# A change to a kernel

A Trainium2 kernel in raw Bass. Each change is traced through the code before it is run; then its result is given, and at the end why.

## The inputs

The reference program's inputs, by name, type and shape:

~~~text
r_user_rep: float32 [512, 512]
r_indices: int32 [512, 50]
L0_rec_item_embeddings: float32 [12500, 512]
L0_rec_W_fuse: float32 [1024, 512]
L0_rec_b_fuse: float32 [512]
L0_rec_W_proj: float32 [512, 12500]
L0_rec_b_proj: float32 [12500]
~~~

## The kernel

This version passes the check below. Parts that the changes do not touch are left out, as marked.

~~~python
from contextlib import ExitStack
import concourse.bass as bass
from concourse import mybir
P = 128
F32 = mybir.dt.float32
F32R = mybir.dt.float32r
I32 = mybir.dt.int32
ALU = mybir.AluOpType
ACT = mybir.ActivationFunctionType
AX_X = mybir.AxisListType.X
TILES = 4
HK = 4
CHUNK = 500
RESIDENT = 7
ROUNDS = 9
UNITS = 7
SLOTS = (11, 11, 17, 17)
LISTING = 2
LISTED = 7
SORTED = 24
RING = 9
USES = tuple(n + (t < LISTING) for t, n in enumerate(SLOTS))
START = tuple(sum(USES[:t]) for t in range(TILES))
HOME_AT = (2, 2, 2, 2)
LAPS_AT = (8, 8, 7, 7)
DVE_FIRST = 7
PE_FIRST = SLOTS[0] - DVE_FIRST
PE_LAST = 0
AHEAD = 5
TURN_EVERY = RESIDENT + 1
HOME_AFTER = (0, 7, 6, 6)
FAR = 1024.0
OUT_SLOTS = 3
BIAS_AT = (4, 5, 6, 7, 0, 1, 2)
COPIED = 3 * RESIDENT + 3
LO_ROW = 32
def retrieval_scores(nc, user_t_in, indices, table, w_fuse, b_fuse, last_item, w_proj, b_proj, out):
    H, B = user_t_in.shape
    K = indices.shape[1] // TILES
    V = table.shape[0]
    CHUNKS = V // CHUNK
    LAST = V - 1
    COLUMNS = SORTED + K
    assert B == TILES * P and H == HK * P and V % CHUNK == 0 and CHUNKS == RESIDENT + 2 * ROUNDS
    assert max(SLOTS) + 2 < SORTED < K and AHEAD + 2 * (RESIDENT - 1) == SLOTS[-1] and SLOTS[0] + 2 + LISTED <= SORTED
    user_dram = user_t_in.rearrange("(k p) n -> k p n", p=P)
    wf_dram = w_fuse.rearrange("(s k p) n -> s p k n", s=2, p=P)
    bp_dram = b_proj.rearrange("(a v) -> a v", a=1)
    out_dram = out.rearrange("(t p) v -> t p v", p=P)
    out_pairs = out.rearrange("(q s p) v -> s p q v", q=2, s=2, p=P)
    with ExitStack() as ctx:
        def sb(name, shape, dt=F32):
            return ctx.enter_context(nc.sbuf_tensor(name, shape, dt))
        def sem(name):
            return ctx.enter_context(nc.semaphore(name))
# ... lines 56 to 89 left out
        with ExitStack() as first:
            def fb(name, shape, dt=F32):
                return first.enter_context(nc.sbuf_tensor(name, shape, dt))
# ... lines 93 to 96 left out
            total = fb("total", [P, H])
            last_rows = fb("last_rows", [P, H])
            wf_ret = fb("wf_ret", [P, HK, H])
            ret_t = fb("ret_t", [P, HK, P])
        part_out = sb("part_out", [P, 2, 2, CHUNK])
        odd_sum = sb("odd_sum", [P, 2, CHUNK])
        first_bias = sb("first_bias", [P, 2, CHUNK])
        s_hi = sb("s_hi", [P, 2, 4, 2, P], F32R)
        s_lo = sb("s_lo", [P, 2, 4, 2, P], F32R)
        f_sum = sb("f_sum", [P, 2, HK * P])
        s_sum = sb("s_sum", [P, 4, 2 * P])
        t_sums = sb("t_sums", [P, 2, 2, CHUNK])
        kept_sums = [f_sum[:, :, 0:CHUNK], odd_sum[:, :, :]]
        pair_bias = [[t[:, j, 0:CHUNK] for j in range(2)] for t in (
            first_bias, s_sum[:, :, :].rearrange("p (a b) n -> p a (b n)", a=2))]
        late_bias = part_out[:, :, :, :].rearrange("p a b n -> p (a b) n")
        pair_out = [part_out[:, 0, :, :], part_out[:, 1, :, :], out_sb[:, 0:2, :]]
        pairs_ps = [ctx.enter_context(nc.psum_tensor(f"pair{i}", [P, 2, 512], F32)) for i in range(4)]
        banks = [pairs_ps[i // 2][:, i % 2, :] for i in range(8)]
        idx = out_sb[:, 0, 0:TILES * K].bitcast(I32)
        key = out_sb[:, 0, TILES * K:2 * TILES * K]
        flags = out_sb[:, 1, 0:TILES * K]
        bias_rows = total[:, 0:CHUNK]
        bias_split = f_lo[:, TILES - 1, :, :].rearrange("p k n -> p (k n)")[:, 0:CHUNK]
        bias_pick = f_hi[:, TILES - 1, 0, 0:RESIDENT]
        kept = [ret_t[:, k, :] for k in range(HK)] + [out_sb[:, 2, j * P:(j + 1) * P] for j in range(2)]
        places = out_sb[:, 2, 2 * P:3 * P]
        scratch = part_out[:, :, :, :].rearrange("p a b n -> p (a b n)")
        spots = scratch[:, 0:LISTING * LISTED * P].rearrange("p (t j m) -> p t j m", t=LISTING, j=LISTED)
        later = scratch[:, (LISTING * LISTED) * P:(LISTING * LISTED + 1) * P]
        places_i = ring[:, RING - 1, 0:P].bitcast(I32)
# ... lines 128 to 185 left out
        projected = sem("projected")
        evacuated = sem("evacuated")
        copied = sem("copied")
        seeded = sem("seeded")
# ... lines 190 to 199 left out
        a_done = sem("a_done")
# ... lines 201 to 205 left out
        sum_kept = sem("sum_kept")
        late_bias_landed = sem("late_bias_landed")
# ... lines 208 to 211 left out
        def raw_of(c):
            return c % 4
        def raw_uses(c):
            return c // 4 + 1
        def chunk_unit(of, c, k):
            if c == 0:
                return (w0_hi, w0_lo)[of][:, k:k + 2, :]
            return (w_hi, w_lo)[of][:, 2 * (c - 1) + k // 2, :, :]
        def chunk_rows(of, c, k):
            if c == 0:
                return (w0_hi, w0_lo)[of][:, k, :]
            return (w_hi, w_lo)[of][:, 2 * (c - 1) + k // 2, k % 2, :]
        def pair_chunk(i, j):
            return RESIDENT + 2 * i + j
        def pair_raw(i, j):
            return (3 - j) if i % 2 else (1 - j)
        def b_block(i, k, j):
            return raws[pair_raw(i, j)][:, 2 * k:2 * k + 2, :]
        def unit_place(i, u):
            return (2 * (RESIDENT - 1) + UNITS * (i % 2) + u) % (2 * UNITS)
        def unit(of, i, u):
            return (w_hi, w_lo)[of][:, unit_place(i, u), :, :]
        B11, T2, B21, T3, T1, T4, B22 = range(UNITS)
        LAST_GROUP = TILES * RESIDENT - 1
        def unit_source(i, u):
            return {B11: b_block(i, 0, 0), B21: b_block(i, 1, 0), B22: b_block(i, 1, 1), T3: b_block(i, 0, 1),
                    T1: t_sums[:, 0, :, :], T2: t_sums[:, 1, :, :], T4: t_sums[:, 1, :, :]}[u]
        def units_made(i, u):
            return UNITS * i + u + 1
        def pair_loads(i):
            return i // 2 + 1
        def static(t):
            return SLOTS[t] + 1
        def place(t, i):
            return (START[t] + i) % RING
        def slot_uses(t, i):
            return (START[t] + i) // RING + 1
        def last_add(t):
            return SLOTS[t] - 1 - PE_LAST if t == 1 else SLOTS[t] - 1
        def adds_done(t, i):
            return (DVE_FIRST if t else 0) + sum(last_add(u) + 1 for u in range(1, t)) + i + 1
        def turn_bank(t):
            return wide_ps[(TURN_EVERY * t - 1) % 3] if t else first_ps
        def group_bank(t, c):
            if group_of(t, c) == LAST_GROUP:
                return wide_ps[1]
            return wide_ps[(TURN_EVERY * t + c) % 3]
        def group_of(t, c):
            return RESIDENT * t + c
        def wait_evacuated(engine, g):
            if g < COPIED:
                engine.wait_ge(copied, g + 1)
            else:
                engine.wait_ge(evacuated, g - COPIED + 1)
        block = ctx.enter_context(nc.Block())
        @block.sync
        def _(sp):
            def load_chunk(c):
                for h in range(2):
                    if c >= 4:
                        sp.wait_ge(lo_ready, 2 * (c - 4) + h + 1)
                    sp.dma_start(raws[raw_of(c)][:, 2 * h:2 * h + 2, :], w_proj[c, :, 2 * h:2 * h + 2, :])\
                      .then_inc(w_landed[raw_of(c)][h], 16)
            def load_bias(c):
                sp.dma_start(bias[:, BIAS_AT[c]:BIAS_AT[c] + 1, 0:CHUNK],
                             bp_dram[:, c * CHUNK:(c + 1) * CHUNK].unsqueeze(1).to_broadcast([P, 1, CHUNK]))\
                  .then_inc(bias_landed[c], 16)
            def store(t, c):
                g = group_of(t, c)
                wait_evacuated(sp, g)
                sp.dma_start(out_dram[t, :, c * CHUNK:(c + 1) * CHUNK], out_sb[:, g % OUT_SLOTS, :])\
                  .then_inc(out_stored[g % OUT_SLOTS], 16)
            sp.dma_start(idx[:, 0:K], indices[:, 0:K]).then_inc(first_idx_landed, 16)
            for k in range(HK):
                sp.dma_start(wf_user[:, k, :], wf_dram[0, :, k, :]).then_inc(wf_user_landed[k], 16)
                if k == 0:
                    sp.dma_start(idx[:, K:TILES * K], indices[:, K:TILES * K]).then_inc(idx_landed, 16)
            sp.dma_start(last_rows[:], last_item.to_broadcast([P, H])).then_inc(last_landed, 16)
            load_chunk(0)
            sp.wait_ge(total_zeroed, 1)
# ... lines 292 to 303 left out
            for c in range(RESIDENT):
                if BIAS_AT[c] >= HK:
                    sp.wait_ge(lo_ready, 2 * 4)
                    load_bias(c)
            for c in range(RESIDENT):
                if BIAS_AT[c] < HK:
                    sp.wait_ge(lo_ready, 2 * RESIDENT)
                    load_bias(c)
            def load_block(i, k, j):
                sp.dma_start(b_block(i, k, j), w_proj[pair_chunk(i, j), :, 2 * k:2 * k + 2, :])\
                  .then_inc(pair_landed[pair_raw(i, j)][k], 16)
            def load_pair(i):
                for j in range(2):
                    for k in range(2):
                        load_block(i, k, j)
            def load_pair_bias(i):
                for j in range(2):
                    c = pair_chunk(i, j)
                    sp.dma_start(pair_bias[i % 2][j].unsqueeze(1),
                                 bp_dram[:, c * CHUNK:(c + 1) * CHUNK].unsqueeze(1).to_broadcast([P, 1, CHUNK]))\
                      .then_inc(pair_bias_landed[i % 2][j], 16)
            def store_pair(i, n):
                e = 4 * i + n
                half, j = ((0, 0), (1, 1), (1, 0), (0, 1))[n]
                c = pair_chunk(i, j)
                sp.wait_ge(pair_evacuated, e + 1)
                sp.dma_start(out_pairs[half, :, :, c * CHUNK:(c + 1) * CHUNK], pair_out[e % OUT_SLOTS])\
                  .then_inc(pair_stored[e % OUT_SLOTS], 16)
            for c in range(RESIDENT):
                store(1, c)
            for k in range(2):
                load_block(0, k, 0)
            for c in range(RESIDENT):
                store(2, c)
                if c == 2:
                    for k in range(2):
                        load_block(0, k, 1)
            sp.wait_ge(seeded, COPIED - RESIDENT)
            for j in range(2):
                load_block(1, 0, j)
            sp.wait_ge(projected, group_of(TILES - 1, 0) + 1)
            sp.dma_start(part_out[:, :, :, :].rearrange("p a b n -> p (a b n)").unsqueeze(1),
                         bp_dram[:, 3 * CHUNK:RESIDENT * CHUNK].unsqueeze(1).to_broadcast([P, 1, 4 * CHUNK]))\
              .then_inc(late_bias_landed, 16)
            load_pair_bias(0)
            for j in range(2):
                load_block(1, 1, 1 - j)
            for c in range(RESIDENT):
                store(3, c)
            sp.wait_ge(s_lo_ready, 2)
            load_pair_bias(1)
            for i in range(ROUNDS):
                if i + 2 < ROUNDS:
                    sp.wait_ge(unit_lo, units_made(i, B22))
                    load_pair(i + 2)
                if i:
                    store_pair(i - 1, 2)
                    if i + 1 < ROUNDS and i > 0:
                        load_pair_bias(i + 1)
                    store_pair(i - 1, 3)
                store_pair(i, 0)
                store_pair(i, 1)
            store_pair(ROUNDS - 1, 2)
            for q in range(2):
                sp.wait_ge(last_evacuated, q + 1)
# ... lines 369 to 376 left out
        def _(pool):
# ... lines 378 to 385 left out
            def gather(to, column, **how):
                return nc.gpsimd.indirect_dma_start(
                    out=to, out_offset=None, in_=table,
                    in_offset=bass.IndirectOffsetOnAxis(ap=column, axis=0), **how)
            def place_free(t, i):
# ... lines 391 to 394 left out
                j = q - START[u]
                if u == 0 and j == SLOTS[0]:
                    pool.wait_ge(ret_turned, 1)
                elif u == 0 and j >= DVE_FIRST:
                    pool.wait_ge(slot_summed, j - DVE_FIRST + 1)
                elif j > last_add(u):
                    pool.wait_ge(late_summed, j - last_add(u))
                else:
                    pool.wait_ge(added, adds_done(u, j))
            def gather_home(t):
                if t:
                    pool.wait_ge(home_added, t)
                gather(home[:], rows[:, t, 0:1]).then_inc(home_landed[t], 16)
            def more_laps(t):
                if t == 0:
                    pool.wait_ge(laps_ready, 1)
                pool.wait_ge(rest_ready, t + 1)
                laps = pool.value_load(laps_i[0:1, t:t + 1], min_val=2, max_val=COLUMNS - SLOTS[t])
                with pool.Fori(1, laps) as lap:
                    pool.wait_ge(lap_row_set[t], lap)
                    pool.wait_ge(home_landed[t], lap * 16)
                    pool.sem_inc(lap_ready, 1)
                    gather(home[:], lap_row[:, t:t + 1], compute_op=ALU.add).then_inc(home_landed[t], 16)
# ... lines 418 to 434 left out
        def _(act):
            for k in range(HK):
                act.dma_start(user_t[:, k, :], user_dram[k]).then_inc(user_landed[k], 16)
            def split_hi(c, halves=(0, 1)):
                for h in halves:
                    act.wait_ge(w_landed[raw_of(c)][h], 16 * raw_uses(c))
                    nc.scalar.copy(chunk_unit(0, c, 2 * h), raws[raw_of(c)][:, 2 * h:2 * h + 2, :])\
                      .then_inc(hi_ready, 1)
            def keep(i):
                nc.scalar.activation(kept[i], ident[:], ACT.Copy, scale=mask[:, 0, DVE_FIRST + i + 1:DVE_FIRST + i + 2])\
                  .then_inc(kept_ready, 1)
            def mean(t):
                act.wait_ge(ret_turned, t + 1)
                if t:
                    act.wait_ge(fused, HK * t)
                for k in range(HK):
                    nc.scalar.mul(ret_t[:, k, :], turn_bank(t)[:, k * P:(k + 1) * P], 1.0 / K).then_inc(ret_ready, 1)
            def fused_hi(t, parts=range(HK)):
                for n in parts:
                    act.wait_ge(fused, HK * t + n + 1)
                    nc.scalar.activation(f_hi[:, t, n, :], fused_ps[n][:, t * P:(t + 1) * P], ACT.Identity,
                                         bias=bf_col[:, n:n + 1]).then_inc(f_hi_ready, 1)
            def keep_last(j):
                act.wait_ge(mask_ready, 2)
                act.wait_ge(fused, HK)
                nc.scalar.activation(ret_t[:, j, :], ident[:], ACT.Copy,
                                     scale=mask[:, 1, last_add(1) + j + 2:last_add(1) + j + 3]).then_inc(kept_ready, 1)
            def copy_out(t, c):
                g = group_of(t, c)
                act.wait_ge(projected, g + 1)
                if g >= OUT_SLOTS:
                    act.wait_ge(out_stored[g % OUT_SLOTS], 16 * (g // OUT_SLOTS))
                nc.scalar.copy(out_sb[:, g % OUT_SLOTS, :], group_bank(t, c)[:, 0:CHUNK]).then_inc(copied, 1)
            def store_first(c):
                act.wait_ge(copied, c + 1)
                act.dma_start(out_dram[0, :, c * CHUNK:(c + 1) * CHUNK], out_sb[:, c % OUT_SLOTS, :])\
                  .then_inc(out_stored[c % OUT_SLOTS], 16)
            def seed(t, c):
                act.wait_ge(bias_landed[c], 16)
                if c == 2:
                    act.wait_ge(ret_ready, HK * (t + 1))
                else:
                    act.wait_ge(copied, group_of(t, c - 3) + 1 if c > 2 else group_of(t - 1, RESIDENT - 2 + c) + 1)
                nc.scalar.copy(group_bank(t, c)[:, 0:CHUNK], bias[:, BIAS_AT[c], 0:CHUNK]).then_inc(seeded, 1)
            act.wait_ge(ident_ready, 1)
            act.wait_ge(mask_ready, 1)
# ... lines 481 to 497 left out
            for c in range(RESIDENT):
# ... lines 499 to 506 left out
                elif c in (0, 1):
                    split_hi(4, (c,))
                elif c in (3, 4):
                    split_hi(6, (c - 3,))
            seed(1, 0)
            fused_hi(1, (0, 1))
            seed(1, 1)
            fused_hi(1, (2, 3))
            seed(1, 2)
            for c in range(RESIDENT - 3):
                copy_out(1, c)
                seed(1, c + 3)
            copy_out(1, RESIDENT - 3)
            copy_out(1, RESIDENT - 2)
            seed(2, 0)
            mean(2)
            copy_out(1, RESIDENT - 1)
            fused_hi(2, (0, 1))
            seed(2, 1)
            fused_hi(2, (2, 3))
            seed(2, 2)
            for c in range(RESIDENT - 3):
                copy_out(2, c)
                seed(2, c + 3)
            copy_out(2, RESIDENT - 3)
            def s_hi_of(q):
                act.wait_ge(s_summed, q + 1)
                nc.scalar.copy(s_hi[:, q, :, :, :].rearrange("p a k n -> p (a k n)"),
                               s_sum[:, :, :].rearrange("p a n -> p (a n)")).then_inc(s_hi_ready, 1)
            def unit_hi_of(i, u):
                if u in (B11, B21):
                    act.wait_ge(pair_landed[pair_raw(i, 0)][u == B21], 16 * pair_loads(i))
                elif u == B22:
                    act.wait_ge(pair_landed[pair_raw(i, 1)][1], 16 * pair_loads(i))
                else:
                    act.wait_ge(t_summed, 4 * i + {T1: 1, T2: 2, T3: 3, T4: 4}[u])
                if i < 2:
                    if unit_place(i, u) < 2 * (RESIDENT - 1):
                        act.wait_ge(projected, group_of(TILES - 1, 1 + unit_place(i, u) // 2) + 1)
                elif u in (B21,):
                    act.wait_ge(c_done, i - 1)
                elif u in (T1, B22):
                    act.wait_ge(b_done, 2 * (i - 2) + (1 if u == T1 else 2))
                else:
                    act.wait_ge(a_done, 4 * (i - 2) + {B11: 1, T2: 2, T3: 3, T4: 4}[u])
                nc.scalar.copy(unit(0, i, u), unit_source(i, u)).then_inc(unit_hi, 1)
            def keep_sum(i, n):
                act.wait_ge(a_done, 4 * i + n + 1)
                if n == 1 and i:
                    act.wait_ge(pair_evacuated, 4 * (i - 1) + 4)
                elif n == 2:
                    act.wait_ge(pair_evacuated, 4 * i + 1)
                elif n == 0 and i:
                    act.wait_ge(pair_evacuated, 4 * (i - 1) + 2)
                nc.scalar.copy(kept_sums[n % 2], a_ps[i % 2][:, :, 0:CHUNK]).then_inc(sum_kept, 1)
            def seed_b(i):
                act.wait_ge(pair_bias_landed[i % 2][1], 16 * (i // 2 + 1))
                if i:
                    act.wait_ge(pair_evacuated, 4 * (i - 1) + 4)
                else:
                    act.wait_ge(f_ready, HK * TILES)
                nc.scalar.copy(b_ps[:, :, 0:CHUNK], pair_bias[i % 2][1].unsqueeze(1).to_broadcast([P, 2, CHUNK]))\
                  .then_inc(b_seeded, 1)
            def seed_c(i):
                act.wait_ge(pair_bias_landed[i % 2][0], 16 * (i // 2 + 1))
                if i:
                    act.wait_ge(pair_evacuated, 4 * (i - 1) + 1)
                else:
                    act.wait_ge(f_ready, HK * TILES)
                nc.scalar.copy(c_ps[:, :, 0:CHUNK], pair_bias[i % 2][0].unsqueeze(1).to_broadcast([P, 2, CHUNK]))\
                  .then_inc(c_seeded, 1)
            unit_hi_of(0, B11)
            copy_out(2, RESIDENT - 2)
            seed(3, 0)
            mean(3)
            copy_out(2, RESIDENT - 1)
            fused_hi(3, (0, 1))
            seed(3, 1)
            fused_hi(3, (2, 3))
            seed(3, 2)
            s_hi_of(0)
            copy_out(3, 0)
            s_hi_of(1)
            copy_out(3, 1)
            unit_hi_of(0, T2)
            copy_out(3, 2)
            unit_hi_of(0, B21)
            unit_hi_of(0, T3)
            seed_b(0)
            seed_c(0)
            for u in (T1, T4, B22):
                unit_hi_of(0, u)
            keep_sum(0, 0)
            unit_hi_of(1, B11)
            keep_sum(0, 1)
            unit_hi_of(1, T2)
            for i in range(ROUNDS):
                more = i + 1 < ROUNDS
                if i:
                    if more:
                        unit_hi_of(i + 1, B11)
                        unit_hi_of(i + 1, T2)
                    keep_sum(i, 0)
                if more:
                    unit_hi_of(i + 1, B21)
                    unit_hi_of(i + 1, T3)
                if i:
                    keep_sum(i, 1)
                    seed_b(i)
                if more:
                    unit_hi_of(i + 1, T1)
                    unit_hi_of(i + 1, T4)
                keep_sum(i, 2)
                if more:
                    seed_c(i + 1)
                    unit_hi_of(i + 1, B22)
        @block.vector
        def _(dve):
            steps = [0]
            def then(instruction):
                steps[0] += 1
                instruction.then_inc(dve_step, 1)
                dve.wait_ge(dve_step, steps[0])
            def keys(a, b):
                here, raw = key[:, a:b], idx[:, a:b]
                then(nc.vector.tensor_scalar(here, raw, 0.0, float(V), ALU.is_lt, ALU.mult))
                then(nc.vector.scalar_tensor_tensor(here, raw, float(LAST), here, ALU.min, ALU.add))
                then(nc.vector.tensor_scalar(here, here, 0.0, -1.0, ALU.max, ALU.mult))
            def number():
                dve.wait_ge(numbered, 1)
                then(nc.vector.tensor_copy(places, places_i))
                dve.wait_ge(numbered, 2)
                then(nc.vector.tensor_copy(listing[:, :, :, 1].rearrange("p t j -> p (t j)"),
                                           list_row[:, 0:1].to_broadcast([P, LISTING * LISTED])))
                nc.vector.tensor_scalar(ones[:], token, 0.0, None, ALU.is_gt).then_inc(places_ready, 1)
                nc.vector.tensor_scalar(later, places, token, None, ALU.is_gt).then_inc(places_ready, 1)
            def key_of(t):
                return key[:, t * K:(t + 1) * K] if t < LISTING else rows[:, t, SORTED:COLUMNS].bitcast(F32)
# ... lines 645 to 670 left out
            def count():
                then(nc.vector.tensor_scalar(flags, key[:], -float(LAST), None, ALU.is_gt))
                then(nc.vector.tensor_reduce(n_inner[:], flags.rearrange("p (t k) -> p t k", k=K), AX_X, ALU.add))
                nc.vector.tensor_scalar(extras[:], n_inner[:, 0:LISTING], -float(static(0) + 1), 0.0, ALU.add, ALU.max)\
                  .then_inc(counted, 1)
                then(nc.vector.tensor_copy(rows[:, LISTING:TILES, SORTED:COLUMNS].bitcast(F32),
                                           key[:, LISTING * K:TILES * K].rearrange("p (t k) -> p t k", k=K)))
# ... lines 678 to 697 left out
            def count_left():
                then(nc.vector.tensor_tensor(taken[:, 1, :], n_inner[:], most[:], ALU.min))
                then(nc.vector.tensor_scalar(taken[:, 0, :], n_inner[:], 1.0, None, ALU.max))
                for a, b in ((0, LISTING), (LISTING, TILES)):
                    m = nc.vector.scalar_tensor_tensor(taken[:, 1, a:b], taken[:, 1, a:b], float(static(a)),
                                                       taken[:, 0, a:b], ALU.max, ALU.subtract)
                then(m)
                nc.vector.scalar_tensor_tensor(n_left[:], taken[:, 1, :], float(K), most[:], ALU.add, ALU.subtract)\
                  .then_inc(n_left_ready, 1)
                dve.wait_ge(n_left_ready, 1)
                dve.wait_ge(last_landed, 16)
            def list_spots(t):
                then(nc.vector.scalar_tensor_tensor(spot[:, t, :], places[:, 0:LISTED], offset[:, t:t + 1],
                                                    mask[:, t, static(t) + 1:static(t) + 1 + LISTED], ALU.add, ALU.mult))
                nc.vector.tensor_tensor(spots[:, t, :, :], places.unsqueeze(1).to_broadcast([P, LISTED, P]),
                                        spot[:, t, :].unsqueeze(2).to_broadcast([P, LISTED, P]), ALU.is_equal)\
                  .then_inc(spots_ready, 1)
            def list_rows(t):
                dve.wait_ge(packed, t + 1)
                nc.vector.tensor_scalar(list_row[:, t:t + 1], list_ps[:, 2 * t:2 * t + 1], -1.0, float(LAST),
                                        ALU.mult, ALU.add).then_inc(listed, 1)
                then(nc.vector.tensor_copy(list_token[:, t:t + 1], list_ps[:, 2 * t + 1:2 * t + 2]))
            def list_taken(t):
                if t:
                    dve.wait_ge(fused, HK)
                nc.vector.tensor_scalar(ret_t[:, PE_LAST, :] if t else kept[PE_FIRST], places, list_token[:, t:t + 1],
                                        None, ALU.is_equal).then_inc(list_kept, 1)
            def add(t, i):
                here = ring[:, place(t, i), :]
                dve.wait_ge(slot_landed[place(t, i)], 16 * slot_uses(t, i))
                if t == 0 and i == 0:
                    nc.vector.tensor_scalar(total_ps[:], here, mask[:, 0, 1:2], None, ALU.mult).then_inc(added, 1)
                    return
                if i == 0:
                    dve.wait_ge(last_added, t + 1)
                elif t and i == HOME_AFTER[t] + 1:
                    dve.wait_ge(home_added, t + 1)
                else:
                    dve.wait_ge(added, adds_done(t, i - 1))
                if i == last_add(t):
                    dve.wait_ge(ret_turned, t)
                nc.vector.scalar_tensor_tensor(total[:] if i == last_add(t) else total_ps[:], here,
                                               mask[:, t, i + 1:i + 2], total_ps[:], ALU.mult, ALU.add).then_inc(added, 1)
            def add_last(t):
                share = n_left[:, t:t + 1]
                if t == 0:
                    dve.wait_ge(added, adds_done(0, DVE_FIRST - 1))
                    nc.vector.scalar_tensor_tensor(total_ps[:], last_rows[:], share, total_ps[:], ALU.mult, ALU.add)\
                      .then_inc(last_added, 1)
                    return
                if t == 1:
                    dve.wait_ge(home_added, 1)
                else:
                    dve.wait_ge(added, adds_done(t - 1, last_add(t - 1)))
                nc.vector.tensor_scalar(total_ps[:], last_rows[:], share, None, ALU.mult).then_inc(last_added, 1)
            def add_home(t):
                if t == 0:
# ... lines 755 to 766 left out
            def split_lo(c, halves=(0, 1)):
                for h in halves:
                    dve.wait_ge(hi_ready, 2 * c + h + 1)
                    raw, hi, lo = raws[raw_of(c)], chunk_unit(0, c, 2 * h), chunk_unit(1, c, 2 * h)
                    for k in range(2):
                        m = nc.vector.tensor_tensor(lo[:, k, :], raw[:, 2 * h + k, :], hi[:, k, :].bitcast(F32),
                                                    ALU.subtract)
                    m.then_inc(lo_ready, 1)
            def bias_lo():
                dve.wait_ge(bias_hi_ready, 3)
                nc.vector.tensor_tensor(bias_split[LO_ROW:LO_ROW + RESIDENT, :], bias_rows[LO_ROW:LO_ROW + RESIDENT, :],
                                        bias_split[LO_ROW:LO_ROW + RESIDENT, :].bitcast(F32), ALU.subtract)\
                  .then_inc(bias_lo_ready, 1)
            def fused_lo(t, parts=range(HK)):
                for n in parts:
                    dve.wait_ge(f_hi_ready, HK * t + n + 1)
                    nc.vector.scalar_tensor_tensor(f_lo[:, t, n, :], fused_ps[n][:, t * P:(t + 1) * P],
                                                   bf_col[:, n:n + 1], f_hi[:, t, n, :].bitcast(F32),
                                                   ALU.add, ALU.subtract).then_inc(f_ready, 1)
            def evacuate(t, c):
                g = group_of(t, c)
                dve.wait_ge(projected, g + 1)
                if g >= OUT_SLOTS:
                    dve.wait_ge(out_stored[g % OUT_SLOTS], 16 * (g // OUT_SLOTS))
                dve.wait_ge(late_bias_landed, 16)
                nc.vector.tensor_tensor(out_sb[:, g % OUT_SLOTS, :], group_bank(t, c)[:, 0:CHUNK],
                                        late_bias[:, c - 3, :], ALU.add).then_inc(evacuated, 1)
            def add_pair(t, i):
                add(t, i)
                add(t, i + 1)
            def f_of(a, k):
                return f_sum[:, a, 2 * k * P:2 * (k + 1) * P]
            def f_total(q):
                dve.wait_ge(f_ready, HK * (2 * q + 2))
                if q == 0:
                    dve.wait_ge(ret_turned, TILES)
                nc.vector.tensor_tensor(f_sum[:, :, :].rearrange("p a n -> p (a n)"),
                                        f_hi[:, 2 * q:2 * q + 2, :, :].rearrange("p t k n -> p (t k n)").bitcast(F32),
                                        f_lo[:, 2 * q:2 * q + 2, :, :].rearrange("p t k n -> p (t k n)").bitcast(F32),
                                        ALU.add).then_inc(f_summed, 1)
            def s_start(q):
                if q:
                    dve.wait_ge(s_lo_ready, q)
                dve.wait_ge(f_summed, q + 1)
                nc.vector.tensor_tensor(s_sum[:, 0, :], f_of(1, 0), f_of(1, 1), ALU.add).then_inc(s_step, 1)
                nc.vector.tensor_tensor(s_sum[:, 2, :], f_of(0, 0), f_of(1, 0), ALU.subtract)
            def s_next(q):
                dve.wait_ge(s_step, 2 * q + 1)
                nc.vector.tensor_tensor(s_sum[:, 1, :], s_sum[:, 0, :], f_of(0, 0), ALU.subtract).then_inc(s_step, 1)
            def s_end(q):
                dve.wait_ge(s_step, 2 * q + 2)
                nc.vector.tensor_tensor(s_sum[:, 3, :], f_of(0, 1), s_sum[:, 1, :], ALU.subtract).then_inc(s_summed, 1)
            def s_lo_of(q):
                dve.wait_ge(s_hi_ready, q + 1)
                nc.vector.tensor_tensor(s_lo[:, q, :, :, :].rearrange("p a k n -> p (a k n)"),
                                        s_sum[:, :, :].rearrange("p a n -> p (a n)"),
                                        s_hi[:, q, :, :, :].rearrange("p a k n -> p (a k n)").bitcast(F32),
                                        ALU.subtract).then_inc(s_lo_ready, 1)
            def t_sum(i, n):
                here, there = [t_sums[:, x, :, :] for x in range(2)]
                if n == 1:
                    dve.wait_ge(pair_landed[pair_raw(i, 0)][0], 16 * pair_loads(i))
                    dve.wait_ge(pair_landed[pair_raw(i, 1)][0], 16 * pair_loads(i))
                    if i:
                        dve.wait_ge(unit_lo, units_made(i - 1, T1))
                    m = nc.vector.tensor_tensor(here, b_block(i, 0, 1), b_block(i, 0, 0), ALU.subtract)
                elif n == 2:
                    dve.wait_ge(pair_landed[pair_raw(i, 1)][1], 16 * pair_loads(i))
                    dve.wait_ge(t_summed, 4 * i + 1)
                    if i:
                        dve.wait_ge(unit_lo, units_made(i - 1, T4))
                    m = nc.vector.tensor_tensor(there, b_block(i, 1, 1), here, ALU.subtract)
                elif n == 3:
                    m = nc.vector.tensor_tensor(b_block(i, 0, 1), b_block(i, 1, 1), b_block(i, 0, 1), ALU.subtract)
                else:
                    dve.wait_ge(pair_landed[pair_raw(i, 0)][1], 16 * pair_loads(i))
                    dve.wait_ge(unit_lo, units_made(i, T2))
                    m = nc.vector.tensor_tensor(there, b_block(i, 1, 0), there, ALU.subtract)
                m.then_inc(t_summed, 1)
            def unit_lo_of(i, u):
                dve.wait_ge(unit_hi, units_made(i, u))
                nc.vector.tensor_tensor(unit(1, i, u), unit_source(i, u), unit(0, i, u).bitcast(F32), ALU.subtract)\
                  .then_inc(unit_lo, 1)
# ... lines 850 to 928 left out
            for t in (1, 2):
                for c in range(RESIDENT):
                    if c < RESIDENT - 1:
                        add(t + 1, AHEAD + 2 * c)
                        add(t + 1, AHEAD + 2 * c + 1)
                        if AHEAD + 2 * c + 1 == HOME_AFTER[t + 1]:
                            add_home(t + 1)
                        if t == 1 and c == 1:
                            sort(3)
                    elif t == 1:
                        add_last(3)
                        add_pair(3, 0)
# ... lines 941 to 949 left out
            fused_lo(3, (1,))
            s_next(0)
            fused_lo(3, (2,))
            s_end(0)
            fused_lo(3, (3,))
            t_sum(0, 1)
            s_lo_of(0)
            f_total(1)
            s_start(1)
            s_next(1)
            s_end(1)
            t_sum(0, 2)
            t_sum(0, 3)
            s_lo_of(1)
            unit_lo_of(0, T2)
            evacuate(3, 3)
            t_sum(0, 4)
            unit_lo_of(0, B21)
            evacuate(3, 4)
            unit_lo_of(0, T3)
            unit_lo_of(0, T1)
            evacuate(3, 5)
            unit_lo_of(0, T4)
            unit_lo_of(0, B22)
            t_sum(1, 1)
            evacuate(3, 6)
            t_sum(1, 2)
            for i in range(ROUNDS):
                more = i + 1 < ROUNDS
                if more and i:
                    t_sum(i + 1, 1)
                    t_sum(i + 1, 2)
                if i:
                    evacuate_pair(i - 1, 2)
# ... lines 984 to 990 left out
                if more:
                    unit_lo_of(i + 1, B21)
                    unit_lo_of(i + 1, T3)
                evacuate_pair(i, 0)
                if more:
                    unit_lo_of(i + 1, T1)
                    unit_lo_of(i + 1, T4)
                evacuate_pair(i, 1)
                if more:
                    unit_lo_of(i + 1, B22)
            evacuate_pair(ROUNDS - 1, 2)
            e = 4 * ROUNDS - 1
# ... lines 1003 to 1008 left out
        def _(pe):
            def user_part(k):
                pe.wait_ge(user_landed[k], 16)
                pe.wait_ge(wf_user_landed[k], 16)
                for n in range(HK):
                    m = nc.tensor.matmul(fused_ps[n][:, :], wf_user[:, k, n * P:(n + 1) * P], user_t[:, k, :],
                                         start=(k == 0), stop=(k == HK - 1))
                return m
            def sum_in(rows_in, taken, first=False, last=False, ps=first_ps):
                for k in range(HK):
                    m = nc.tensor.matmul(ps[:, k * P:(k + 1) * P], rows_in[:, k * P:(k + 1) * P], taken,
                                         start=(first and k == 0), stop=last, skip_group_check=True)
                return m
            def turn_slots():
                wait_evacuated(pe, group_of(0, RESIDENT - 3))
                for j in range(PE_LAST + 1):
                    i = last_add(1) + 1 + j
                    if j < PE_LAST:
                        pe.wait_ge(kept_ready, PE_FIRST + j + 1)
                    else:
                        pe.wait_ge(list_kept, 2)
                    pe.wait_ge(slot_landed[place(1, i)], 16 * slot_uses(1, i))
                    sum_in(ring[:, place(1, i), :], ret_t[:, j, :], first=(j == 0), ps=turn_bank(1)).then_inc(late_summed, 1)
            def turn_sum(t):
                if t == 1:
                    turn_slots()
                    pe.wait_ge(added, adds_done(1, last_add(1)))
                    sum_in(total[:], ident[:], last=True, ps=turn_bank(1)).then_inc(ret_turned, 1)
                    return
                wait_evacuated(pe, group_of(t - 1, RESIDENT - 3))
                pe.wait_ge(added, adds_done(t, last_add(t)))
                for k in range(HK):
                    m = nc.tensor.transpose(turn_bank(t)[:, k * P:(k + 1) * P], total[:, k * P:(k + 1) * P], ident[:])
                m.then_inc(ret_turned, 1)
            def fuse(t):
                if t == 0:
                    pe.wait_ge(wf_ret_landed, 16)
                for n in range(HK):
                    for k in range(HK):
                        if n == 0:
                            pe.wait_ge(ret_ready, HK * t + k + 1)
                        m = nc.tensor.matmul(fused_ps[n][:, t * P:(t + 1) * P], wf_ret[:, k, n * P:(n + 1) * P],
                                             ret_t[:, k, :], start=False, stop=(k == HK - 1), skip_group_check=True)
                    m.then_inc(fused, 1)
            def project(t, c, ps, first=False, halfway=None, begun=False, on_bias=False):
                for k in range(HK):
                    if t == 0 and k % 2 == 0:
                        pe.wait_ge(lo_ready, 2 * c + k // 2 + 1)
                    if first:
                        pe.wait_ge(f_ready, HK * t + k + 1)
                    if halfway is not None and k == HK // 2:
                        turn_sum(halfway)
                    hi, lo = chunk_rows(0, c, k), chunk_rows(1, c, k)
                    for f, w, begin in ((f_hi, hi, k == 0 and not begun), (f_hi, lo, False), (f_lo, hi, False)):
                        m = nc.tensor.matmul(ps[:, 0:CHUNK], f[:, t, k, :], w, start=begin,
                                             stop=(f is f_lo and k == HK - 1), skip_group_check=on_bias)
                m.then_inc(projected, 1)
            def project_resident(t, c, halfway=None):
                g = group_of(t, c)
                if t and g < COPIED:
                    pe.wait_ge(seeded, g - RESIDENT + 1)
                elif g == LAST_GROUP:
                    wait_evacuated(pe, g - 2)
                elif g >= 3:
                    wait_evacuated(pe, g - 3)
                if g == 0:
                    pe.wait_ge(bias_lo_ready, 1)
                    pe.wait_ge(listed, LISTING)
                if t == 0:
                    nc.tensor.matmul(group_bank(t, c)[:, 0:CHUNK],
                                     bias_pick[:, c:c + 1].to_broadcast([P, P]),
                                     bias_split, start=True, stop=False)
                project(t, c, group_bank(t, c), first=(c == 0), halfway=halfway, begun=(g < COPIED),
                        on_bias=(RESIDENT <= g < COPIED))
            def sum_slot(i):
                if i < SLOTS[0]:
                    pe.wait_ge(kept_ready, i - DVE_FIRST + 1)
                else:
                    pe.wait_ge(list_kept, 1)
                pe.wait_ge(slot_landed[place(0, i)], 16 * slot_uses(0, i))
                return sum_in(ring[:, place(0, i), :], kept[i - DVE_FIRST], first=(i == DVE_FIRST), last=(i == SLOTS[0]))
            def pack_list(t):
                pe.wait_ge(spots_ready, t + 1)
                for j in range(LISTED):
                    m = nc.tensor.matmul(list_ps[:, 2 * t:2 * t + 2], spots[:, t, j, :], listing[:, t, j, :],
                                         start=(j == 0), stop=(j == LISTED - 1), skip_group_check=True)
                m.then_inc(packed, 1)
# ... lines 1096 to 1098 left out
            for t in range(TILES):
                nc.tensor.matmul(first_ps[:, t * P:(t + 1) * P], n_inner[:, t:t + 1].to_broadcast([P, P]), ident[:],
                                 start=True, stop=True)
            pe.wait_ge(places_ready, 2)
            nc.tensor.matmul(offset_ps[:, 0:LISTING], later, extras[:], start=True, stop=True)
            nc.tensor.matmul(offset_ps[:, LISTING:2 * LISTING], ones[:, 0:1].to_broadcast([P, P]), extras[:],
                             start=True, stop=True).then_inc(counts_moved, 1)
            user_part(1)
# ... lines 1107 to 1124 left out
            def block_product(i, u, ps, rows_of, start=False, stop=False, pairs=range(2)):
                pe.wait_ge(unit_lo, units_made(i, u))
                for q in pairs:
                    for k in range(2):
                        f, f_rest = rows_of(q, k)
                        hi, lo = unit(0, i, u)[:, k, :], unit(1, i, u)[:, k, :]
                        nc.tensor.matmul(ps[:, q, 0:CHUNK], f, hi, start=start and k == 0, stop=False,
                                         skip_group_check=True)
                        nc.tensor.matmul(ps[:, q, 0:CHUNK], f, lo, start=False, stop=False, skip_group_check=True)
                        m = nc.tensor.matmul(ps[:, q, 0:CHUNK], f_rest, hi, start=False, stop=stop and k == 1,
                                             skip_group_check=True)
                return m
            def f_rows(half, k0):
                return lambda q, k: (f_hi[:, 2 * q + half, k0 + k, :], f_lo[:, 2 * q + half, k0 + k, :])
            def s_rows(n):
                return lambda q, k: (s_hi[:, q, n, k, :], s_lo[:, q, n, k, :])
            wait_evacuated(pe, group_of(TILES - 1, RESIDENT - 4))
            for i in range(ROUNDS):
                a = a_ps[i % 2]
                if i == 1:
                    wait_evacuated(pe, LAST_GROUP)
                elif i >= 2:
                    pe.wait_ge(pair_evacuated, 4 * (i - 2) + 3)
                block_product(i, B11, a, f_rows(0, 0), start=True).then_inc(a_done, 1)
                if i:
                    pe.wait_ge(pair_evacuated, 4 * (i - 1) + 2)
                    block_product(i - 1, B22, b_ps, s_rows(3), stop=True).then_inc(b_done, 1)
                else:
                    project_resident(TILES - 1, RESIDENT - 1)
# ... lines 1154 to 1156 left out
                pe.wait_ge(c_seeded, i + 1)
                block_product(i, B21, c_ps, f_rows(0, 2), stop=True).then_inc(c_done, 1)
                pe.wait_ge(sum_kept, 3 * i + 2)
                block_product(i, T3, a, s_rows(2)).then_inc(a_done, 1)
                pe.wait_ge(b_seeded, i + 1)
                block_product(i, T1, b_ps, s_rows(0)).then_inc(b_done, 1)
                pe.wait_ge(sum_kept, 3 * i + 3)
                block_product(i, T4, a, f_rows(1, 2), stop=True).then_inc(a_done, 1)
            pe.wait_ge(pair_evacuated, 4 * (ROUNDS - 1) + 2)
            for q in range(2):
                block_product(ROUNDS - 1, B22, b_ps, s_rows(3), stop=True, pairs=(q,)).then_inc(last_done, 1)
def kernel(**inputs):
    import numpy as np
# ... lines 1170 to 1186 left out
    for name, a in laid.items():
        arrays[name] = np.ascontiguousarray(a)
        args.append(nc.dram_tensor(name, a.shape, mybir.dt.from_np(a.dtype), kind="ExternalInput").ap())
    shape = (user.shape[0], w_proj.shape[1])
    args.append(nc.dram_tensor("logits", shape, F32, kind="ExternalOutput").ap())
# ... lines 1192 to 1195 left out
~~~

## The check

Each version is built for the chip and then run in the instruction-level simulator with its race detector on. The run must end, and the outputs must be finite and agree with the reference within bounds. A version can fail by a data race, a semaphore race, a deadlock, NaN or inf, wrong values, a read of memory that it has not written, or a refusal by the build. The simulator fills memory that was never written with NaN and refuses most reads of bytes that still belong to an earlier tile.

## Change 1, to the kernel above

~~~diff
--- before.py
+++ after.py
@@ -31,8 +31,8 @@
 HOME_AFTER = (0, 7, 6, 6)
 FAR = 1024.0
 OUT_SLOTS = 3
-BIAS_AT = (4, 5, 6, 7, 0, 1, 2)
-COPIED = 3 * RESIDENT + 3
+BIAS_AT = (4, 5, 6, 7, 0, 2, 3)
+COPIED = 3 * RESIDENT + 5
 LO_ROW = 32
 def retrieval_scores(nc, user_t_in, indices, table, w_fuse, b_fuse, last_item, w_proj, b_proj, out):
     H, B = user_t_in.shape
@@ -109,7 +109,6 @@
         kept_sums = [f_sum[:, :, 0:CHUNK], odd_sum[:, :, :]]
         pair_bias = [[t[:, j, 0:CHUNK] for j in range(2)] for t in (
             first_bias, s_sum[:, :, :].rearrange("p (a b) n -> p a (b n)", a=2))]
-        late_bias = part_out[:, :, :, :].rearrange("p a b n -> p (a b) n")
         pair_out = [part_out[:, 0, :, :], part_out[:, 1, :, :], out_sb[:, 0:2, :]]
         pairs_ps = [ctx.enter_context(nc.psum_tensor(f"pair{i}", [P, 2, 512], F32)) for i in range(4)]
         banks = [pairs_ps[i // 2][:, i % 2, :] for i in range(8)]
@@ -335,21 +334,27 @@
                 load_block(0, k, 0)
             for c in range(RESIDENT):
                 store(2, c)
+                if c == 4:
+                    sp.wait_ge(seeded, 2 * RESIDENT)
+                    load_block(1, 1, 1)
                 if c == 2:
                     for k in range(2):
                         load_block(0, k, 1)
-            sp.wait_ge(seeded, COPIED - RESIDENT)
-            for j in range(2):
-                load_block(1, 0, j)
-            sp.wait_ge(projected, group_of(TILES - 1, 0) + 1)
-            sp.dma_start(part_out[:, :, :, :].rearrange("p a b n -> p (a b n)").unsqueeze(1),
-                         bp_dram[:, 3 * CHUNK:RESIDENT * CHUNK].unsqueeze(1).to_broadcast([P, 1, 4 * CHUNK]))\
-              .then_inc(late_bias_landed, 16)
-            load_pair_bias(0)
-            for j in range(2):
-                load_block(1, 1, 1 - j)
+            sp.wait_ge(seeded, 2 * RESIDENT + 2)
+            load_block(1, 0, 0)
             for c in range(RESIDENT):
+                if c == 1:
+                    sp.wait_ge(projected, group_of(TILES - 1, 0) + 1)
+                    load_pair_bias(0)
+                    sp.dma_start(odd_sum[:, :, :].rearrange("p j n -> p (j n)").unsqueeze(1),
+                                 bp_dram[:, 5 * CHUNK:RESIDENT * CHUNK].unsqueeze(1).to_broadcast([P, 1, 2 * CHUNK]))\
+                      .then_inc(late_bias_landed, 16)
                 store(3, c)
+                if c == 1:
+                    sp.wait_ge(seeded, 2 * RESIDENT + 5)
+                    load_block(1, 0, 1)
+                if c == 2:
+                    load_block(1, 1, 0)
             sp.wait_ge(s_lo_ready, 2)
             load_pair_bias(1)
             for i in range(ROUNDS):
@@ -554,6 +559,8 @@
                 act.wait_ge(a_done, 4 * i + n + 1)
                 if n == 1 and i:
                     act.wait_ge(pair_evacuated, 4 * (i - 1) + 4)
+                elif n == 1:
+                    wait_evacuated(act, LAST_GROUP)
                 elif n == 2:
                     act.wait_ge(pair_evacuated, 4 * i + 1)
                 elif n == 0 and i:
@@ -586,16 +593,21 @@
             seed(3, 2)
             s_hi_of(0)
             copy_out(3, 0)
+            seed(3, 3)
             s_hi_of(1)
             copy_out(3, 1)
+            seed(3, 4)
             unit_hi_of(0, T2)
+            unit_hi_of(0, B21)
             copy_out(3, 2)
-            unit_hi_of(0, B21)
             unit_hi_of(0, T3)
             seed_b(0)
             seed_c(0)
-            for u in (T1, T4, B22):
-                unit_hi_of(0, u)
+            copy_out(3, 3)
+            unit_hi_of(0, T1)
+            unit_hi_of(0, T4)
+            copy_out(3, 4)
+            unit_hi_of(0, B22)
             keep_sum(0, 0)
             unit_hi_of(1, B11)
             keep_sum(0, 1)
@@ -790,7 +802,7 @@
                     dve.wait_ge(out_stored[g % OUT_SLOTS], 16 * (g // OUT_SLOTS))
                 dve.wait_ge(late_bias_landed, 16)
                 nc.vector.tensor_tensor(out_sb[:, g % OUT_SLOTS, :], group_bank(t, c)[:, 0:CHUNK],
-                                        late_bias[:, c - 3, :], ALU.add).then_inc(evacuated, 1)
+                                        odd_sum[:, c - 5, :], ALU.add).then_inc(evacuated, 1)
             def add_pair(t, i):
                 add(t, i)
                 add(t, i + 1)
@@ -962,10 +974,8 @@
             t_sum(0, 3)
             s_lo_of(1)
             unit_lo_of(0, T2)
-            evacuate(3, 3)
             t_sum(0, 4)
             unit_lo_of(0, B21)
-            evacuate(3, 4)
             unit_lo_of(0, T3)
             unit_lo_of(0, T1)
             evacuate(3, 5)
@@ -1052,12 +1062,12 @@
                     m.then_inc(fused, 1)
             def project(t, c, ps, first=False, halfway=None, begun=False, on_bias=False):
                 for k in range(HK):
+                    if halfway is not None and k == HK // 2:
+                        turn_sum(halfway)
                     if t == 0 and k % 2 == 0:
                         pe.wait_ge(lo_ready, 2 * c + k // 2 + 1)
                     if first:
                         pe.wait_ge(f_ready, HK * t + k + 1)
-                    if halfway is not None and k == HK // 2:
-                        turn_sum(halfway)
                     hi, lo = chunk_rows(0, c, k), chunk_rows(1, c, k)
                     for f, w, begin in ((f_hi, hi, k == 0 and not begun), (f_hi, lo, False), (f_lo, hi, False)):
                         m = nc.tensor.matmul(ps[:, 0:CHUNK], f[:, t, k, :], w, start=begin,
~~~

### Trace

**Step 1. Hunks in order.**
- Constants: `BIAS_AT` slots of chunks 5 and 6 go from 1, 2 to 2, 3. `COPIED` goes from 24 to 26, so tile 3 groups 24 and 25 move from `evacuated` to `copied`.
- `late_bias` (a view of `part_out`) goes.
- SP: the blocks of round 1 (`raws[3]`, `raws[2]`) are reordered under new `seeded` waits. The late bias goes to `odd_sum`, chunks 5 and 6 only. `load_pair_bias(0)` moves.
- `keep_sum`: case (0, 1) waits for `LAST_GROUP`.
- ACT: adds `seed(3, 3)`, `seed(3, 4)`, `copy_out(3, 3)`, `copy_out(3, 4)`; `unit_hi_of(0, B21)` moves up.
- `evacuate` reads `odd_sum[:, c - 5, :]`; DVE drops `evacuate(3, 3)` and `evacuate(3, 4)`.
- PE: `turn_sum(halfway)` runs before the `lo_ready` and `f_ready` waits.

**Step 2. Which bytes are the bias slots?** The declaration of `bias` is left out. Slots 4 to 7 are loaded at `lo_ready` 8, when chunk 3 is finished; of the four raws only `raws[3]` has no later chunk. Slots 0 to 3 wait for `lo_ready` 14, and `load_block(0, ...)` takes `raws[1]` and `raws[0]` during tile 1's and tile 2's stores, so they fit `raws[2]`. Chunks 0 to 3 sit at about `raws[3]` rows 0 to 3, and chunks 4, 5, 6 at about `raws[2]` rows 0, 2, 3. Row 3 is new for a bias; `load_bias` fills it and `bias_landed[6]` guards its reader.

**Step 3. Do the round 1 loads overwrite a live bias?** `pair_raw(1, 0)` is 3 and `pair_raw(1, 1)` is 2. The seeds count 7 for tile 1, 14 after tile 2, then 15 to 19 for (3,0) to (3,4).
- `load_block(1, 1, 1)` writes `raws[2]` rows 2:4 (chunks 5, 6) after `seeded` 14. Tile 3 seeds neither chunk, so both are dead.
- `load_block(1, 0, 0)` writes `raws[3]` rows 0:2 (chunks 0, 1) after `seeded` 16, which includes `seed(3, 1)`.
- `load_block(1, 0, 1)` writes `raws[2]` rows 0:2 (chunk 4) after `seeded` 19, its last reader.
- `load_block(1, 1, 0)` writes `raws[3]` rows 2:4 (chunks 2, 3), later on SP than the same wait; those seeds are numbers 17 and 18.

Each raw half has its own `pair_landed` semaphore and receives one round 1 load, so no later DMA can fill an earlier wait.

**Step 4. The added seeds and PSUM.** For tile 3, `group_bank` is bank c % 3, except chunk 6, which is bank 1. `seed(3, 3)` writes bank 0 after `copied` 22, the copy of group 21. `seed(3, 4)` writes bank 1 after `copied` 23, the copy of group 22. PE waits `seeded` 18 and 19 for groups 24 and 25 (`g - RESIDENT + 1`).

Both run with `begun=True`, so no matmul starts them. Would they overwrite the seed? The Trainium skill's PSUM page says that ScalarE writes leave the `has_written` bits alone and that a matmul without `first_mm` adds where the bit is set. Groups 21 and 22 wrote the same 500 columns with no later clear in those banks, so the bits stay set and the seed is added to. `skip_group_check` covers them, since `RESIDENT <= g < COPIED`.

Group 26 (bank 2) now waits `copied` 24, the copy of group 23, and starts its own group. Group 27 (bank 1) waits for group 25, `copied` 26. Neither receives a bias by seed; both receive it in `evacuate`. Each of chunks 3 to 6 gets its bias once.

**Step 5. `odd_sum` as a bias buffer.** The load covers `bp_dram` columns 2500:3500 into [P, 1, 1000]; `odd_sum` holds 2 x 500, and c - 5 is 0 or 1. Shapes match the SBUF operand for DVE.

Is the memory free? These late tensors are allocated after the `first` stack closes, so they may overlay that stack's tensors, `wf_ret`, `last_rows` and `total` among them. SP waits `projected` 22, kept with the moved load. Group 21 needs `f_ready` 16, which follows the fusion of tile 3, hence `ret_ready` 16 and the last turn of `total`. The early users have ended.

Reads follow `late_bias_landed` 16. The next writer is `keep_sum(0, 1)`. `elif n == 1: wait_evacuated(act, LAST_GROUP)` means `evacuated` 2, incremented by exactly `evacuate(3, 5)` and `evacuate(3, 6)`. That closes the write after read.

**Step 6. Does that new ACT wait make a cycle?** `evacuate(3, 6)` needs `projected` 28. PE reaches that after B11 of round 0 and `copied` 26; `copy_out(3, 4)` is earlier on ACT. On DVE it stands behind `unit_lo_of(0, T4)`, `unit_lo_of(0, B22)` and `t_sum(1, 1)`. Their `unit_hi` producers precede `keep_sum(0, 0)` on ACT, and SP issues both `raws` first halves by its c == 1 trip. It also needs `out_stored[0]` at 144, nine stores, the ninth being `store(3, 3)`, after `copy_out(3, 3)`. Nothing here waits for `keep_sum(0, 1)`.

**Step 7. The other waits around tile 3.** ACT copies (3,0), seeds (3,3), copies (3,1), seeds (3,4), then T2 and B21, then copies (3,2).
- T2 needs `t_summed` 2; on DVE that follows `s_lo_of(0)`, whose `s_hi_of(0)` came earlier.
- B21 has place (12 + 2) % 14 = 0 and waits `projected` 23, group 22, already copied by `copy_out(3, 1)`.
- T1 and T4 (places 2, 3) wait 24; B22 (place 4) waits 25. The hi order still matches `units_made`.
- `copy_out(3, 3)` needs `store(3, 0)`; `copy_out(3, 4)` needs `store(3, 1)`. SP before `store(3, 1)` waits only for `projected` 22 and the copies.
- SP's `seeded` 19 follows `copied` 23; its producer `seed(3, 4)` comes directly after `copy_out(3, 1)`.
- `seed_b(0)` and `seed_c(0)` need `load_pair_bias(0)`, issued before `store(3, 1)`.

PE's `wait_evacuated(pe, group_of(TILES - 1, RESIDENT - 4))` now resolves to `copied` 25, before B11. ACT reaches `copy_out(3, 3)` without needing `a_done`. Round 1 on PE now waits `evacuated` 2.

**Step 8. `part_out` without the late load.** Its early readers are PE's `pack_list` and the `later` product. Tile 0's first projection waits `listed`, and `counts_moved` precedes that, so a write after `a_done` of round 0 lies behind both. `evacuate_pair` is left out; the printed lines show no further dependence on the removed load.

**Step 9. The moved `turn_sum`.** Could an ordering it needs have come from `lo_ready`? Its operands have their own waits: `list_kept` or `kept_ready`, `slot_landed`, `added`, and `wait_evacuated` for the bank. Could it block? Formerly both waits had to be met before PE did anything more for this projection, so neither needed an intervening PE result. Reversing them only makes `late_summed` and `ret_turned` earlier. The call sites are left out, but the argument holds for each.

**Step 10. Weighing.** Slots, counts, banks and queue orders agree, and no cycle was found. The riskiest new access is ACT's overwrite of `odd_sum` after it served as bias; `wait_evacuated(act, LAST_GROUP)` closes it. The early load over chunks 5 and 6 is closed by `sp.wait_ge(seeded, 2 * RESIDENT)`. The residue is the unseen declaration of `bias` and the left-out lines. The forecast is a pass.

Verdict before the run: it passes the check (chance of passing: 87 in 100).

### Result

The version passed the check. It also gave the right result on a Trainium2 chip.

## Why change 1 passed

A near version failed with a data race:

~~~text
RaceCondition: Single-core race (core 0)
WRITE(odd_sum) without proper synchronization with prior op READ(odd_sum) which is DVE instruction #214, but this WRITE is only synchronized with DVE instructions through #210.
Prior Instruction I-1798 : DVE TensorTensor wait:S[late_bias_landed]>=16 out=[dt.float32@out_sb_set+1000:[[1500, 128], [1, 500]]] in=[dt.float32@pair3_set+512:[[1024, 128], [1, 500]], dt.float32@odd_sum_set:[[1000, 128], [1, 500]]] op=AluOpType.add  update:S[evacuated]++1
Current Instruction I-931 : ACT TensorCopy wait:S[a_done]>=2 out=[dt.float32@odd_sum_set:[[1000, 128], [1, 1000]]] in=[dt.float32@pair2_set:[[1024, 128], [512, 2], [1, 500]]]  update:S[sum_kept]++1
~~~

From that version to this one:

~~~diff
--- before.py
+++ after.py
@@ -560,4 +560,6 @@
                 if n == 1 and i:
                     act.wait_ge(pair_evacuated, 4 * (i - 1) + 4)
+                elif n == 1:
+                    wait_evacuated(act, LAST_GROUP)
                 elif n == 2:
                     act.wait_ge(pair_evacuated, 4 * i + 1)
@@ -605,6 +607,6 @@
             unit_hi_of(0, T1)
             unit_hi_of(0, T4)
+            copy_out(3, 4)
             unit_hi_of(0, B22)
-            copy_out(3, 4)
             keep_sum(0, 0)
             unit_hi_of(1, B11)
~~~

The place most easily broken is `odd_sum`. The change makes it the bias buffer of chunks 5 and 6, and `keep_sum(0, 1)` later overwrites it with `a_ps`. The only older wait in that call is `act.wait_ge(a_done, 4 * i + n + 1)`, here `a_done` 2. PE issues the last group's projection before that point, but `evacuate(3, 5)` and `evacuate(3, 6)` run on DVE, and this PE count says nothing about DVE having read.

The added `elif n == 1:` branch calls `wait_evacuated(act, LAST_GROUP)`. Group 27 with `COPIED` 26 gives `evacuated` 2, which exactly those two adds increment. So both reads end before the write, and the wait closes no cycle: neither add depends on `keep_sum(0, 1)`.

The near version lacks that branch. Its other difference, `copy_out(3, 4)` after `unit_hi_of(0, B22)`, lies before `keep_sum(0, 0)` in both versions and waits for no DVE read of `odd_sum`. Its message names ACT's write to `odd_sum`, waiting only for `a_done` 2, against DVE #214, an add reading the first half of `odd_sum` and incrementing `evacuated`. Output slot 2 makes it group 26, `evacuate(3, 5)`. The write was ordered with DVE only through #210. The rule, from the message and the code, is that a buffer's new reader needs an order before its next writer on another engine.

The race detector pins the order; the chip run gave the right result.

The trace in hindsight. The forecast was right, and the trace reached the real cause. Step 5 decided it: it found `keep_sum(0, 1)` as the next writer of `odd_sum` and closed it with `evacuated` 2. Step 6 then showed that this wait makes no cycle.

Step 7 has one false statement: "SP before `store(3, 1)` waits only for `projected` 22 and the copies". SP also waits there for `seeded` 14 and 16, from `sp.wait_ge(seeded, 2 * RESIDENT)` and `sp.wait_ge(seeded, 2 * RESIDENT + 2)`. Both counts come from ACT seeds issued before `copy_out(3, 3)`, so its conclusion stands.

Step 2 placed the bias slots in `raws[3]` and `raws[2]` by inference, since the declaration is left out. Steps 8 and 9 also rest partly on left-out lines. The pass is consistent with all three.

To carry over. When a change gives an existing scratch buffer a new reader, find the buffer's next writer on another engine and check that it is ordered after that read, for example by a wait on a count which that reader increments; a matmul count that only shows the reader's input is ready does not cover it.
